# A change to a kernel

A Trainium2 kernel in Tile for eight cores. Each change is traced through the code before it is run; then its result is given, and at the end why.

## The inputs

From the reference program:

~~~python
kernel_name = 'mk_adj_resnorm_d4_adj_128_1f6218'
~~~

The reference program's inputs, by name, type and shape, before any split over the cores:

~~~text
x: bfloat16 [64, 256, 128]
adj: bfloat16 [64, 256, 256]
L0_gnn_W: bfloat16 [256, 128]
L0_gnn_b: bfloat16 [128]
L1_gnn_W_in: bfloat16 [128, 128]
L1_gnn_b_in: bfloat16 [128]
L1_gnn_W_out: bfloat16 [128, 128]
L1_gnn_b_out: bfloat16 [128]
L1_gnn_W_node: bfloat16 [128, 128]
L1_gnn_b_node: bfloat16 [128]
L1_gnn_W_upd: bfloat16 [128, 384]
L1_gnn_b_upd: bfloat16 [128]
L2_gnn_W0: bfloat16 [128, 128]
L2_gnn_b0: bfloat16 [128]
L2_gnn_W1: bfloat16 [128, 128]
L2_gnn_b1: bfloat16 [128]
L2_gnn_W2: bfloat16 [128, 128]
L2_gnn_b2: bfloat16 [128]
L3_gnn_W1: bfloat16 [256, 128]
L3_gnn_b1: bfloat16 [128]
L3_gnn_g1: bfloat16 [128]
L3_gnn_be1: bfloat16 [128]
L3_gnn_W2: bfloat16 [256, 128]
L3_gnn_b2: bfloat16 [128]
L3_gnn_g2: bfloat16 [128]
L3_gnn_be2: bfloat16 [128]
~~~

## The kernel

This version passes the check below. Parts that the changes do not touch are left out, as marked.

~~~python
import numpy as np
import concourse.bass as bass
import concourse.tile as tile
from concourse import mybir
F32 = mybir.dt.float32
F16 = mybir.dt.float16
BF16 = mybir.dt.bfloat16
ALU = mybir.AluOpType
ACTF = mybir.ActivationFunctionType
AX = mybir.AxisListType
P = 128
NB = 8
EPS = 1e-5
BANKS = [[(2 * i, 2, 256)] for i in range(7)] + [
# ... lines 15 to 18 left out
NBK = len(BANKS)
COLS = NBK * 512
def _groups():
    g = [(0, 0, 14, 256)]
    for bi in range(7, NBK):
        off = bi * 512
        for (k0, G, n) in BANKS[bi]:
            g.append((off, k0, G, n))
            off += G * n
        assert off == (bi + 1) * 512
    return g
GROUPS = _groups()
def _segs():
    r = []
    for b2 in range(NBK // 2):
        l, off = [], 0
        for bk in (2 * b2, 2 * b2 + 1):
            for (k0, G, n) in BANKS[bk]:
                if l and l[-1][3] == n and l[-1][1] + l[-1][2] == k0:
                    o_, k_, G_, _ = l.pop()
                    l.append((o_, k_, G_ + G, n))
                else:
                    l.append((off, k0, G, n))
                off += G * n
        r.append(l)
    return r
SEGS = _segs()
def _consts():
    kc = np.zeros(COLS, np.float32)
    ncols = np.zeros(256, np.float32)
    for (off, k0, G, n) in GROUPS:
        kc[off : off + G * n] = np.repeat(513 + k0 + np.arange(G), n)
        ncols[:n] += G
    return kc, ncols
def input_shard_spec():
    return {}
def kernel(tc, ins, outs):
    nc = tc.nc
    out = outs[0]
    pid = nc.partition_id()
    kc_np, ncols_np = _consts()
# ... lines 60 to 70 stand in the diff
        def act(o, i, f=ACTF.Copy, **kw):
            nc.scalar.activation(o, i, f, **kw)
        def ts(o, i, s1, s2, op0, op1=None, eng=None, **kw):
            eng = eng or nc.vector
            if op1 is None:
                eng.tensor_scalar(out=o, in0=i, scalar1=s1, scalar2=s2, op0=op0, **kw)
            else:
                eng.tensor_scalar(out=o, in0=i, scalar1=s1, scalar2=s2, op0=op0, op1=op1, **kw)
        def tt(o, a, b, op, eng=None):
            (eng or nc.vector).tensor_tensor(out=o, in0=a, in1=b, op=op)
        def stt(o, a, s, b, op0, op1):
            nc.vector.scalar_tensor_tensor(out=o, in0=a, scalar=s, in1=b, op0=op0, op1=op1)
        xall = cp.tile([P, NB, 2, P], BF16, name="xall")
        aall = cp.tile([P, NB, 2, 256], BF16, name="aall")
        xv = ins["x"].rearrange("b (p k) d -> p b k d", k=2)
        av = ins["adj"].rearrange("b (p k) j -> p b k j", k=2)
        for b in range(NB):
            nc.sync.dma_start(out=aall[:, b : b + 1, :, :], in_=av[:, bass.ds(pid * NB + b, 1), :, :])
            nc.sync.dma_start(out=xall[:, b : b + 1, :, :], in_=xv[:, bass.ds(pid * NB + b, 1), :, :])
        def const(name, arr, dt, bcast=None):
            arr = np.asarray(arr, np.float32)
            import ml_dtypes
            npdt = {BF16: ml_dtypes.bfloat16, F16: np.float16, F32: np.float32}[dt]
            h = nc.inline_tensor(arr.astype(npdt), name=name)
            shp = list(arr.shape)
            if bcast:
                shp = [bcast] + shp[1:]
            t = cp.tile(shp, dt, name=name)
            src = h[:, :]
            if bcast:
                src = h[:, :].broadcast_to(shp)
            nc.scalar.dma_start(out=t[:], in_=src)
            return t
        eye = np.eye(P)
        id16 = const("id16", eye, F16)
        idbf = const("idbf", eye, BF16)
        idf32 = const("idf32", eye, F32)
        iota = const("iota", np.arange(256)[None], F16, bcast=P)
        ucum = const("ucum", np.triu(np.ones((P, P))) + 512 * eye, F16)
        kcon = const("kcon", kc_np[None], F16, bcast=P)
        c512 = const("c512", np.full((P, P), 512.0), BF16)
# ... lines 112 to 118 stand in the diff
        ecc = const("ecc", ecc_np.reshape(P, -1), F16)
        onesrow = onesb[0:1, :]
        onesrow256 = const("onesrow256", np.ones((1, 512)), BF16)
        def wload(key, shape, view=None):
            t = cp.tile(shape, BF16, name="w_" + key)
            nc.gpsimd.dma_start(out=t[:], in_=view if view is not None else ins[key][:, :])
            return t
        w0 = wload("L0_gnn_W", [P, 2, P], ins["L0_gnn_W"].rearrange("(t d) o -> d t o", t=2))
        win = wload("L1_gnn_W_in", [P, P])
        wout = wload("L1_gnn_W_out", [P, P])
        wnode = wload("L1_gnn_W_node", [P, P])
        wupd = wload("L1_gnn_W_upd", [P, 3 * P])
        l2w0 = wload("L2_gnn_W0", [P, P])
        l2w1 = wload("L2_gnn_W1", [P, P])
        l2w2 = wload("L2_gnn_W2", [P, P])
        l3w1 = wload("L3_gnn_W1", [P, 2, P], ins["L3_gnn_W1"].rearrange("(t d) o -> d t o", t=2))
        l3w2 = wload("L3_gnn_W2", [P, 2, P], ins["L3_gnn_W2"].rearrange("(t d) o -> d t o", t=2))
        def row(key):
            t = cp.tile([1, P], BF16, name="r_" + key)
            nc.gpsimd.dma_start(out=t[:], in_=ins[key][:].unsqueeze(0))
            return t
        def col(key):
            t = cp.tile([P, 1], BF16, name="cb_" + key)
            nc.gpsimd.dma_start(out=t[:], in_=ins[key][:].unsqueeze(1))
            f = cp.tile([P, 1], F32, name="cf_" + key)
            nc.vector.tensor_copy(f[:], t[:])
            return f
        def bcrow(key):
            t = cp.tile([P, P], BF16, name="bb_" + key)
            nc.gpsimd.dma_start(out=t[:], in_=ins[key][:].unsqueeze(0).broadcast_to([P, P]))
            return t
        b0c = col("L0_gnn_b")
        g1c = col("L3_gnn_g1")
        be1c = col("L3_gnn_be1")
        b1row = row("L3_gnn_b1")
        biniorow = cp.tile([1, 2, P], BF16, name="bio")
        nc.gpsimd.dma_start(out=biniorow[:, 0, :], in_=ins["L1_gnn_b_in"][:].unsqueeze(0))
        nc.gpsimd.dma_start(out=biniorow[:, 1, :], in_=ins["L1_gnn_b_out"][:].unsqueeze(0))
        bnoderow = row("L1_gnn_b_node")
        bupdrow = row("L1_gnn_b_upd")
        l2b0row = row("L2_gnn_b0")
        l2b1row = row("L2_gnn_b1")
        l2b2row = row("L2_gnn_b2")
        l3b2row = row("L3_gnn_b2")
        g2b = bcrow("L3_gnn_g2")
# ... lines 164 to 169 stand in the diff
        tt(wpd[:], w0[:, 0, :], w0[:, 1, :], ALU.subtract)
# ... lines 171 to 177 stand in the diff
        nc.vector.tensor_copy(wnodeT[:], psw[:, 256:384])
        nc.vector.tensor_copy(wupdT[:].rearrange("p a b -> p (a b)"), psw[:, 384:768])
        w1c = cp.tile([P, 2, P], F16, name="w1c")
        rs_ = cp.tile([P, 2], F32, name="w1rs")
        nc.vector.tensor_reduce(rs_[:], l3w1[:], AX.X, ALU.add)
        ts(rs_[:], rs_[:], 1.0 / P, None, ALU.mult)
        for t_ in range(2):
            ts(w1c[:, t_, :], l3w1[:, t_, :], rs_[:, t_ : t_ + 1], None, ALU.subtract)
        b1cr = cp.tile([1, P], F16, name="b1cr")
        br = cp.tile([1, 1], F32, name="b1rs")
        nc.vector.tensor_reduce(br[:], b1row[:], AX.X, ALU.add)
        ts(br[:], br[:], 1.0 / P, None, ALU.mult)
        ts(b1cr[:], b1row[:], br[:, 0:1], None, ALU.subtract)
        gb = cp.tile([P, 1], F32, name="gb")
# ... lines 192 to 203 stand in the diff
            for k in range(2):
# ... lines 205 to 216 stand in the diff
            if eng == "act":
                act(o[:], ps[:, 0:256])
# ... lines 219 to 314 stand in the diff
            rng = wp.tile([P, 1], F32, name="rng")
            inv = wp.tile([P, 1], F32, name="inv")
            bq = wp.tile([P, 1], F32, name="bq")
            nc.vector.tensor_reduce(qmin[:], pq[:, 0:256], AX.X, ALU.min)
            nc.vector.tensor_reduce(rng[:], pq[:, 0:256], AX.X, ALU.max)
            tt(rng[:], rng[:], qmin[:], ALU.subtract)
# ... lines 321 to 581 stand in the diff
                for h in range(2):
# ... lines 583 to 606 stand in the diff
~~~

## The check

Each version is built for the chip and then run in the instruction-level simulator with its race detector on. The run must end, and the outputs must be finite and agree with the reference within bounds. A version can fail by a data race, a semaphore race, a deadlock, NaN or inf, wrong values, a read of memory that it has not written, or a refusal by the build. The simulator fills memory that was never written with NaN and refuses most reads of bytes that still belong to an earlier tile. Tile gives a tile its slot at its first write; tiles of one tag take their slots in the order in which the code first writes them, while other ready work may be reordered; a deadlock over slots is found when the kernel is built.

## Change 1, to the kernel above

~~~diff
--- before.py
+++ after.py
@@ -60,11 +60,12 @@
     from contextlib import ExitStack
     with ExitStack() as ctx:
         cp = ctx.enter_context(tc.sbuf_pool(name="consts", bufs=1))
-        wp = ctx.enter_context(tc.sbuf_pool(name="work", bufs=2))
+        wp = ctx.enter_context(tc.sbuf_pool(name="work", bufs=1))
         sp = ctx.enter_context(tc.sbuf_pool(name="sel", bufs=1))
         pbig = ctx.enter_context(tc.psum_pool(name="pbig", bufs=2))
         pu = ctx.enter_context(tc.psum_pool(name="pu", bufs=1))
-        pm = ctx.enter_context(tc.psum_pool(name="pm", bufs=2))
+        pm = ctx.enter_context(tc.psum_pool(name="pm", bufs=1))
+        cur = {"m": "mA"}
         dp = ctx.enter_context(tc.tile_pool(name="dram", bufs=2, space=bass.MemoryType.DRAM))
         def mm(o, l, r, start, stop):
             nc.tensor.matmul(o, l, r, start=start, stop=stop)
@@ -112,7 +113,9 @@
         onesb = const("onesb", np.ones((P, P)), BF16)
         onesh = const("onesh", np.full((P, P), 0.5), F16)
         negi = const("negi", -np.tile(np.arange(256), 2)[None], BF16)
-        nco = const("nco", np.concatenate([ncols_np, np.zeros(256)])[None], BF16)
+        nco = const("nco", np.concatenate([ncols_np, ncols_np])[None], BF16)
+        onesh256 = const("onesh256", np.full((P, 256), 0.5), F16)
+        id16b = const("id16b", np.concatenate([eye, eye], 1), F16)
         ecc_np = np.zeros((P, 2 * NBK, 32))
         for c in range(2 * NBK):
             ecc_np[:, c, c] = 1
@@ -164,6 +167,10 @@
         be2b = bcrow("L3_gnn_be2")
         epsc = cp.tile([P, 1], F32, name="epsc")
         nc.vector.memset(epsc[:], EPS)
+        eps2 = cp.tile([P, 2], F32, name="eps2")
+        nc.vector.memset(eps2[:], EPS)
+        mhalf = cp.tile([P, 2], F32, name="mhalf")
+        nc.vector.memset(mhalf[:], -0.5)
         neg1c = cp.tile([P, 1], F32, name="neg1c")
         nc.vector.memset(neg1c[:], -1.0)
         wpd = cp.tile([P, P], F16, name="wpd")
@@ -171,7 +178,7 @@
         wioT = cp.tile([P, 2, P], BF16, name="wioT")
         wnodeT = cp.tile([P, P], BF16, name="wnodeT")
         wupdT = cp.tile([P, 3, P], BF16, name="wupdT")
-        psw = pm.tile([P, 1024], BF16, name="m", tag="m")
+        psw = pm.tile([P, 1024], BF16, name="m", tag=cur["m"])
         for i, w in enumerate([win[:], wout[:], wnode[:], wupd[:, 0:P], wupd[:, P : 2 * P], wupd[:, 2 * P :]]):
             nc.tensor.transpose(psw[:, i * P : (i + 1) * P], w, idbf[:])
         nc.vector.tensor_copy(wioT[:].rearrange("p a b -> p (a b)"), psw[:, 0:256])
@@ -192,12 +199,20 @@
         act(gb[:], be1c[:], ACTF.Gelu)
         gbb = cp.tile([P, P], BF16, name="gbb")
         ts(gbb[:], onesb[:], gb[:, 0:1], None, ALU.mult)
-        psg = pm.tile([P, 512], F32, name="m", tag="m")
+        psg = pm.tile([P, 512], F32, name="m", tag=cur["m"])
         mm(psg[:, 0:P], gbb[:], l3w2[:, 1, :], True, True)
         gpos = cp.tile([P, P], BF16, name="gpos")
         gneg = cp.tile([1, P], BF16, name="gneg")
         nc.vector.tensor_copy(gpos[:], psg[:, 0:P])
         ts(gneg[:], gpos[0:1, :], -1.0, None, ALU.mult)
+        cnt = {}
+        def nosync(a, b):
+            tc.add_manual_dep(
+                a.ins,
+                b.ins.name,
+                mybir.DependencyInfo(mybir.DependencyClass.NoSync, mybir.DependencyReason.DATA),
+                reason="keep activation tables grouped",
+            )
         def layernorm(o, src, tag):
             st = wp.tile([P, 2, 6], F32, name="st" + tag)
             mv = wp.tile([P, 2, 2], F32, name="mv" + tag)
@@ -205,12 +220,13 @@
                 nc.vector.bn_stats(st[:, k, :], src[:, k, :])
                 nc.vector.bn_aggr(mv[:, k, :], st[:, k, :])
             r = wp.tile([P, 2], F32, name="r" + tag)
-            act(r[:], mv[:, :, 1], ACTF.Ln, bias=epsc[:, 0:1])
-            act(r[:], r[:], ACTF.Exp, scale=-0.5)
+            tt(r[:], mv[:, :, 1], eps2[:], ALU.add, eng=nc.gpsimd)
+            tt(r[:], r[:], mhalf[:], ALU.pow, eng=nc.gpsimd)
+            yield
             for k in range(2):
                 ts(o[:, k, :], src[:, k, :], mv[:, k, 0:1], r[:, k : k + 1], ALU.subtract, ALU.mult)
         def transp2(src, dt, ident, tag, eng="act"):
-            ps = pm.tile([P, 1024], dt, name="m", tag="m")
+            ps = pm.tile([P, 1024], dt, name="m", tag=cur["m"])
             for k in range(2):
                 nc.tensor.transpose(ps[:, k * P : (k + 1) * P], src[:, k, :], ident[:])
             o = wp.tile([P, 256], dt, name=tag)
@@ -219,96 +235,66 @@
             else:
                 nc.vector.tensor_copy(o[:], ps[:, 0:256])
             return o
-        def stage_a(b):
+        def newm(dt=F32):
+            return pm.tile([P, 512 if dt == F32 else 1024], dt, name="m", tag=cur["m"])
+        def flat(t):
+            return t[:].rearrange("p a b -> p (a b)")
+        def flat3(t):
+            return t[:].rearrange("p a b c -> p (a b c)")
+        def stage_a(b, s):
             A = aall[:, b, :, :]
             Aj = A.rearrange("p k (q t) -> p k t q", t=2)
-            s = {}
-            ps = pm.tile([P, 1024], BF16, name="m", tag="m")
+            ps = newm(BF16)
             for jb in range(2):
                 for ib in range(2):
                     c = (jb * 2 + ib) * P
                     nc.tensor.transpose(ps[:, c : c + P], Aj[:, ib, jb, :], idbf[:])
-            AT = wp.tile([P, 2, 256], BF16, name="AT")
-            act(AT[:].rearrange("p a b -> p (a b)"), ps[:, 0:512])
+            AT = wp.tile([P, 2, 256], BF16, name="AT", bufs=3)
+            act(flat(AT), ps[:, 0:512])
             s["AT"] = AT
-            pk = pm.tile([P, 512], F32, name="m", tag="m")
-            pk2 = pm.tile([P, 512], F32, name="m", tag="m")
-            mm(pk[:, 0:512], onesrow, negi[:], True, False)
-            for h in range(2):
-                mm(pk[:, h * 256 : (h + 1) * 256], c512[:], AT[:, h, :], False, h == 1)
+            yield
+            pk2 = newm()
             for ib in range(2):
                 for h in range(2):
                     c = ib * 2 + h
                     mm(pk2[:, c : c + 1], AT[:, h, ib * P : (ib + 1) * P], c512[:, 0:1], True, False)
                     mm(pk2[:, c : c + 1], negi[:, ib * P : (ib + 1) * P], onesrow[:, 0:1], False, True)
-            keyp = wp.tile([P, 4], F32, name="keyp")
-            nc.vector.tensor_copy(keyp[:], pk2[:, 0:4])
+            for ib in range(2):
+                for h in range(2):
+                    mm(pk2[:, 4 + ib : 5 + ib], AT[:, h, ib * P : (ib + 1) * P], onesb[:, 0:1], h == 0, h == 1)
+            keyp = wp.tile([P, 6], F32, name="keyp")
+            nc.vector.tensor_copy(keyp[:], pk2[:, 0:6])
+            yield
+            pk = newm()
+            mm(pk[:, 0:512], onesrow, negi[:], True, False)
+            for h in range(2):
+                mm(pk[:, h * 256 : (h + 1) * 256], c512[:], AT[:, h, :], False, h == 1)
             rank = wp.tile([P, 4], F32, name="rank")
-            junk = wp.tile([P, 256], BF16, name="junk", bufs=1)
-            Pi = wp.tile([P, 2, 2, 256], BF16, name="Pi")
+            junk = wp.tile([P, 256], BF16, name="junk")
+            Pi = wp.tile([P, 2, 2, 256], BF16, name="Pi", bufs=3)
             for ib in range(2):
                 for h in range(2):
                     c = ib * 2 + h
                     ts(junk[:], pk[:, h * 256 : (h + 1) * 256], keyp[:, c : c + 1], None, ALU.is_gt, ALU.add, accum_out=rank[:, c : c + 1])
                     ts(Pi[:, ib, h, :], iota[:], rank[:, c : c + 1], None, ALU.is_equal)
+                yield
             s["Pi"] = Pi
-            pa = pm.tile([P, 512], F32, name="m", tag="m")
+            pa = newm()
             for h in range(2):
                 for ib in range(2):
                     mm(pa[:, h * 256 : (h + 1) * 256], Aj[:, ib, h, :], Pi[:, ib, h, :], ib == 0, ib == 1)
-            ApT = wp.tile([P, 2, 256], BF16, name="ApT")
-            act(ApT[:].rearrange("p a b -> p (a b)"), pa[:])
+            ApT = wp.tile([P, 2, 256], BF16, name="ApT", bufs=3)
+            act(flat(ApT), pa[:])
             s["ApT"] = ApT
-            pc = pm.tile([P, 512], F32, name="m", tag="m")
-            mm(pc[:], ucum[:], ApT[:].rearrange("p a b -> p (a b)"), True, True)
+            yield
+            pc = newm()
+            mm(pc[:], ucum[:], flat(ApT), True, True)
             Cm = wp.tile([P, 2, 256], F16, name="Cm")
-            act(Cm[:].rearrange("p a b -> p (a b)"), pc[:])
-            S = sp.tile([P, 2, COLS], F16, name="S", bufs=2)
-            s["S"] = S
-            for (off, k0, G, n) in GROUPS:
-                o = S[:, :, off : off + G * n].rearrange("p h (k r) -> p h k r", k=G)
-                i0 = Cm[:, :, 0:n].unsqueeze(2).broadcast_to([P, 2, G, n])
-                i1 = kcon[:, off : off + G * n].rearrange("p (k r) -> p k r", k=G).unsqueeze(1).broadcast_to([P, 2, G, n])
-                tt(o, i0, i1, ALU.is_equal)
-            pp = pm.tile([P, 1024], BF16, name="m", tag="m")
-            for h in range(2):
-                for rb in range(2):
-                    for ib in range(2):
-                        c = ((h * 2 + rb) * 2 + ib) * P
-                        nc.tensor.transpose(pp[:, c : c + P], Pi[:, ib, h, rb * P : (rb + 1) * P], idbf[:])
-            PiT = wp.tile([P, 2, 2, 256], BF16, name="PiT")
-            act(PiT[:].rearrange("p a b c -> p (a b c)"), pp[:])
-            s["PiT"] = PiT
-            pd = pm.tile([P, 512], F32, name="m", tag="m")
-            for ib in range(2):
-                for h in range(2):
-                    mm(pd[:, ib : ib + 1], AT[:, h, ib * P : (ib + 1) * P], onesb[:, 0:1], h == 0, h == 1)
-            deg = wp.tile([P, 2], F32, name="deg")
-            pos = wp.tile([P, 2], F32, name="degpos")
-            ts(deg[:], pd[:, 0:2], 1.0, None, ALU.add)
-            ts(pos[:], deg[:], 0.0, None, ALU.is_gt)
-            ts(deg[:], deg[:], 1e-30, None, ALU.max)
-            dinv = wp.tile([P, 2], F32, name="dinv")
-            act(dinv[:], deg[:], ACTF.Ln)
-            act(dinv[:], dinv[:], ACTF.Exp, scale=-0.5)
-            tt(dinv[:], dinv[:], pos[:], ALU.mult)
-            An = wp.tile([P, 2, 256], F16, name="An", bufs=1)
-            for ib in range(2):
-                Anv = An[:, ib, :].rearrange("p (q t) -> p t q", t=2)
-                ts(An[:, ib, :], A[:, ib, :], dinv[:, ib : ib + 1], None, ALU.mult)
-                stt(Anv[:, ib, :], id16[:], dinv[:, ib : ib + 1], Anv[:, ib, :], ALU.mult, ALU.add)
-            pn = pm.tile([P, 1024], F16, name="m", tag="m")
-            Anj = An[:].rearrange("p k (q t) -> p k t q", t=2)
-            for jb in range(2):
-                for ib in range(2):
-                    c = (jb * 2 + ib) * P
-                    nc.tensor.transpose(pn[:, c : c + P], Anj[:, ib, jb, :], id16[:])
-            NAT = wp.tile([P, 2, 256], F16, name="NAT")
-            for jb in range(2):
-                act(NAT[:, jb, :], pn[:, jb * 256 : (jb + 1) * 256], scale=dinv[:, jb : jb + 1])
-            s["NAT"] = NAT
+            act(flat(Cm), pc[:])
+            yield
             xT = transp2(xall[:, b, :, :], BF16, idbf, "xT")
-            pq = pm.tile([P, 512], F32, name="m", tag="m")
+            yield
+            pq = newm()
             mm(pq[:, 0:256], w0[:, 1, :], xT[:], True, True)
             mm(pq[:, 256:512], wpd[:], xT[:], True, True)
             qmin = wp.tile([P, 1], F32, name="qmin")
@@ -321,261 +307,337 @@
             ts(rng[:], rng[:], 1e-30, None, ALU.max)
             nc.vector.reciprocal(inv[:], rng[:])
             tt(bq[:], b0c[:], qmin[:], ALU.add)
-            qs = wp.tile([P, 256], F16, name="qs", bufs=1)
+            yield
+            qs = wp.tile([P, 256], F16, name="qs")
             ts(qs[:], pq[:, 0:256], qmin[:, 0:1], inv[:, 0:1], ALU.subtract, ALU.mult)
-            pb = wp.tile([P, 256], F32, name="pb", bufs=1)
+            pb = wp.tile([P, 256], F32, name="pb")
             act(pb[:], pq[:, 256:512], ACTF.Identity, bias=bq[:, 0:1])
-            pqt = pm.tile([P, 1024], F16, name="m", tag="m")
+            pqt = newm(F16)
             for k in range(2):
                 nc.tensor.transpose(pqt[:, k * P : (k + 1) * P], qs[:, k * P : (k + 1) * P], id16[:])
-            qn = wp.tile([P, 2, P], F16, name="qn", bufs=1)
-            nc.vector.tensor_copy(qn[:].rearrange("p a b -> p (a b)"), pqt[:, 0:256])
+            qn = wp.tile([P, 2, P], F16, name="qn")
+            nc.vector.tensor_copy(flat(qn), pqt[:, 0:256])
+            yield
+            S = sp.tile([P, 2, COLS], F16, name="S", bufs=3)
+            s["S"] = S
+            segs = [(0, 0, 4, 256), (1024, 4, 4, 256), (2048, 8, 4, 256), (3072, 12, 2, 256)] + GROUPS[1:]
+            for (off, k0, G, n) in segs:
+                o = S[:, :, off : off + G * n].rearrange("p h (k r) -> p h k r", k=G)
+                i0 = Cm[:, :, 0:n].unsqueeze(2).broadcast_to([P, 2, G, n])
+                i1 = kcon[:, off : off + G * n].rearrange("p (k r) -> p k r", k=G).unsqueeze(1).broadcast_to([P, 2, G, n])
+                tt(o, i0, i1, ALU.is_equal)
+                yield
             M = wp.tile([P, 2, 256], F16, name="M")
             for h in range(2):
-                acc = wp.tile([P, 2, 256], F16, name="acc")
+                acc = wp.tile([P, 4, 256], F16, name="acc", bufs=2)
                 for b2 in range(NBK // 2):
+                    cur["m"] = "mA"
                     pt = pbig.tile([P, 1024], F32, name="big", tag="big")
                     for e in range(2):
                         c = (b2 * 2 + e) * 512
                         mm(pt[:, e * 512 : (e + 1) * 512], qn[:, h, :], S[:, h, c : c + 512], True, True)
-                    ev = wp.tile([P, 1024], F16, name="mev")
+                    if b2 == 0:
+                        act(flat(acc), pt[:])
+                        yield
+                        continue
+                    ev = wp.tile([P, 1024], F16, name="mev", bufs=2)
                     act(ev[:], pt[:])
-                    for e in range(2):
-                        bk = b2 * 2 + e
-                        off = e * 512
-                        for (k0, G, n) in BANKS[bk]:
-                            v = ev[:, off : off + G * n].rearrange("p (k r) -> p k r", k=G)
-                            off += G * n
-                            if bk == 0:
-                                nc.vector.tensor_copy(acc[:], v)
-                            elif G == 2:
-                                tt(acc[:, :, 0:n], acc[:, :, 0:n], v, ALU.max)
-                            else:
-                                rd = wp.tile([P, 32], F16, name="rd")
-                                nc.vector.tensor_reduce(rd[:, 0:n], v.rearrange("p k r -> p r k"), AX.X, ALU.max)
-                                tt(acc[:, 0, 0:n], acc[:, 0, 0:n], rd[:, 0:n], ALU.max)
+                    for (off, k0, G, n) in SEGS[b2]:
+                        v = ev[:, off : off + G * n].rearrange("p (k r) -> p k r", k=G)
+                        if G <= 4:
+                            tt(acc[:, 0:G, 0:n], acc[:, 0:G, 0:n], v, ALU.max)
+                        else:
+                            rd = wp.tile([P, 32], F16, name="rd", bufs=2)
+                            nc.vector.tensor_reduce(rd[:, 0:n], v.rearrange("p k r -> p r k"), AX.X, ALU.max)
+                            tt(acc[:, 0, 0:n], acc[:, 0, 0:n], rd[:, 0:n], ALU.max)
+                    yield
+                tt(acc[:, 0:2, :], acc[:, 0:2, :], acc[:, 2:4, :], ALU.max)
                 tt(M[:, h, :], acc[:, 0, :], acc[:, 1, :], ALU.max)
-            pmt = pm.tile([P, 1024], F16, name="m", tag="m")
+            yield
+            pp = newm(BF16)
+            for h in range(2):
+                for rb in range(2):
+                    for ib in range(2):
+                        c = ((h * 2 + rb) * 2 + ib) * P
+                        nc.tensor.transpose(pp[:, c : c + P], Pi[:, ib, h, rb * P : (rb + 1) * P], idbf[:])
+            PiT = wp.tile([P, 2, 2, 256], BF16, name="PiT", bufs=3)
+            act(flat3(PiT), pp[:])
+            s["PiT"] = PiT
+            yield
+            deg = wp.tile([P, 2], F32, name="deg")
+            pos = wp.tile([P, 2], F32, name="degpos")
+            ts(deg[:], keyp[:, 4:6], 1.0, None, ALU.add)
+            ts(pos[:], deg[:], 0.0, None, ALU.is_gt)
+            ts(deg[:], deg[:], 1e-30, None, ALU.max)
+            dinv = wp.tile([P, 2], F32, name="dinv")
+            tt(dinv[:], deg[:], mhalf[:], ALU.pow, eng=nc.gpsimd)
+            tt(dinv[:], dinv[:], pos[:], ALU.mult, eng=nc.gpsimd)
+            yield
+            An = wp.tile([P, 2, 256], F16, name="An")
+            for ib in range(2):
+                Anv = An[:, ib, :].rearrange("p (q t) -> p t q", t=2)
+                ts(An[:, ib, :], A[:, ib, :], dinv[:, ib : ib + 1], None, ALU.mult)
+                stt(Anv[:, ib, :], id16[:], dinv[:, ib : ib + 1], Anv[:, ib, :], ALU.mult, ALU.add)
+            pn = newm(F16)
+            Anj = An[:].rearrange("p k (q t) -> p k t q", t=2)
+            for jb in range(2):
+                for ib in range(2):
+                    c = (jb * 2 + ib) * P
+                    nc.tensor.transpose(pn[:, c : c + P], Anj[:, ib, jb, :], id16[:])
+            NAT = wp.tile([P, 2, 256], F16, name="NAT", bufs=2)
+            for jb in range(2):
+                act(NAT[:, jb, :], pn[:, jb * 256 : (jb + 1) * 256], scale=dinv[:, jb : jb + 1])
+            s["NAT"] = NAT
+            yield
+            pmt = newm(F16)
             for h in range(2):
                 for rb in range(2):
                     c = (h * 2 + rb) * P
                     nc.tensor.transpose(pmt[:, c : c + P], M[:, h, rb * P : (rb + 1) * P], id16[:])
-            MT = wp.tile([P, 2, 2, P], F16, name="MT", bufs=1)
-            act(MT[:].rearrange("p a b c -> p (a b c)"), pmt[:, 0:512])
-            pun = pm.tile([P, 512], F32, name="m", tag="m")
+            MT = wp.tile([P, 2, 2, P], F16, name="MT")
+            act(flat3(MT), pmt[:, 0:512])
+            yield
+            pun = newm()
             for h in range(2):
                 for rb in range(2):
                     mm(pun[:, h * 256 : (h + 1) * 256], MT[:, h, rb, :], PiT[:, h, rb, :], rb == 0, rb == 1)
-            hm = wp.tile([P, 256], F32, name="hm", bufs=1)
+            hm = wp.tile([P, 256], F32, name="hm")
             nc.vector.tensor_reduce(hm[:], pun[:].rearrange("p (h r) -> p r h", h=2), AX.X, ALU.max)
+            yield
             stt(hm[:], hm[:], rng[:, 0:1], pb[:], ALU.mult, ALU.add)
-            yT = wp.tile([P, 2, P], F32, name="yT", bufs=1)
-            stt(yT[:].rearrange("p a b -> p (a b)"), hm[:], 0.0, xT[:], ALU.max, ALU.add)
-            py = pm.tile([P, 512], F32, name="m", tag="m")
+            yT = wp.tile([P, 2, P], F32, name="yT")
+            stt(flat(yT), hm[:], 0.0, xT[:], ALU.max, ALU.add)
+            py = newm()
             for k in range(2):
                 nc.tensor.transpose(py[:, k * P : (k + 1) * P], yT[:, k, :], idf32[:])
-            x1 = wp.tile([P, 2, P], F16, name="x1")
-            layernorm(x1[:], py[:, 0:256].rearrange("p (k d) -> p k d", k=2), "a")
+            x1 = wp.tile([P, 2, P], F16, name="x1", bufs=2)
+            yield from layernorm(x1[:], py[:, 0:256].rearrange("p (k d) -> p k d", k=2), "a")
             s["x1"] = x1
-            return s
-        def stage_b(b, s):
+        def stage_b(b, s, after):
             A = aall[:, b, :, :]
             Aj = A.rearrange("p k (q t) -> p k t q", t=2)
             AT, NAT, x1 = s["AT"], s["NAT"], s["x1"]
             x1T = transp2(x1, F16, id16, "x1T")
+            yield
             pt = pbig.tile([P, 1024], F32, name="big", tag="big")
             for k in range(2):
-                mm(pt[:, k * 256 : (k + 1) * 256], x1T[:, k * P : (k + 1) * P], wioT[:].rearrange("p a b -> p (a b)"), True, False)
-                mm(pt[:, k * 256 : (k + 1) * 256], onesrow, biniorow[:].rearrange("p a b -> p (a b)"), False, True)
+                mm(pt[:, k * 256 : (k + 1) * 256], x1T[:, k * P : (k + 1) * P], flat(wioT), True, False)
+                mm(pt[:, k * 256 : (k + 1) * 256], onesrow, flat(biniorow), False, True)
             mm(pt[:, 512:768], wnodeT[:], x1T[:], True, False)
             mm(pt[:, 512:768], bnoderow[:], onesrow256[:, 0:256], False, True)
-            e = wp.tile([P, 768], BF16, name="e1", bufs=1)
-            act(e[:], pt[:, 0:768], ACTF.Exp)
+            e = wp.tile([P, 768], BF16, name="e1")
+            i = nc.scalar.activation(e[:], pt[:, 0:768], ACTF.Exp)
+            if after is not None:
+                nosync(i, after)
             ts(e[:], e[:], 1.0, -1.0, ALU.min, ALU.add)
-            rep = wp.tile([P, 768], BF16, name="rep", bufs=1)
+            rep = wp.tile([P, 768], BF16, name="rep")
             stt(rep[:], pt[:, 0:768], 0.0, e[:], ALU.max, ALU.add)
-            ag = pm.tile([P, 512], F32, name="m", tag="m")
+            yield
+            ag = newm()
             for k in range(2):
                 mm(ag[:, 0:256], rep[:, k * 256 : k * 256 + P], AT[:, k, :], k == 0, k == 1)
             for k in range(2):
                 mm(ag[:, 256:512].rearrange("p (t q) -> p t q", t=2), rep[:, k * 256 + P : k * 256 + 256], Aj[:, k, :, :], k == 0, k == 1)
-            ags = wp.tile([P, 512], BF16, name="ags", bufs=1)
+            ags = wp.tile([P, 512], BF16, name="ags")
             act(ags[:], ag[:])
-            up = pm.tile([P, 512], F32, name="m", tag="m")
+            yield
+            up = newm()
             for k in range(2):
                 o = up[:, k * P : (k + 1) * P]
                 mm(o, ags[:, k * P : (k + 1) * P], wupdT[:, 0, :], True, False)
                 mm(o, rep[:, 512 + k * P : 512 + (k + 1) * P], wupdT[:, 1, :], False, False)
                 mm(o, ags[:, 256 + k * P : 256 + (k + 1) * P], wupdT[:, 2, :], False, False)
                 mm(o, onesrow, bupdrow[:], False, True)
-            th = wp.tile([P, 256], F32, name="th", bufs=1)
+            th = wp.tile([P, 256], F32, name="th")
             act(th[:], up[:, 0:256], ACTF.Tanh)
-            y = wp.tile([P, 2, P], F32, name="y2", bufs=1)
-            tt(y[:].rearrange("p a b -> p (a b)"), th[:], x1[:].rearrange("p a b -> p (a b)"), ALU.add)
+            y = wp.tile([P, 2, P], F32, name="y2")
+            tt(flat(y), th[:], flat(x1), ALU.add)
+            yield
             x2 = wp.tile([P, 2, P], F16, name="x2")
-            layernorm(x2[:], y[:], "b")
+            yield from layernorm(x2[:], y[:], "b")
             x2T = transp2(x2, F16, id16, "x2T")
-            ph = pm.tile([P, 512], F32, name="m", tag="m")
+            yield
+            ph = newm()
             mm(ph[:, 0:256], l2w0[:], x2T[:], True, False)
             mm(ph[:, 0:256], l2b0row[:], onesrow256[:, 0:256], False, True)
-            e2 = wp.tile([P, 256], F16, name="e2", bufs=1)
+            e2 = wp.tile([P, 256], F16, name="e2")
             act(e2[:], ph[:, 0:256], ACTF.Exp)
             ts(e2[:], e2[:], 1.0, None, ALU.min)
             act(e2[:], e2[:], ACTF.Exp, bias=neg1c[:, 0:1])
             ts(e2[:], e2[:], -1.0, None, ALU.add)
-            hT = wp.tile([P, 256], BF16, name="hT", bufs=1)
+            hT = wp.tile([P, 256], BF16, name="hT")
             stt(hT[:], ph[:, 0:256], 0.0, e2[:], ALU.max, ALU.add)
-            t1p = pm.tile([P, 512], F32, name="m", tag="m")
+            yield
+            t1p = newm()
             for k in range(2):
                 mm(t1p[:, k * P : (k + 1) * P], hT[:, k * P : (k + 1) * P], l2w1[:], True, True)
-            t1 = wp.tile([P, 2, P], BF16, name="t1", bufs=1)
-            act(t1[:].rearrange("p a b -> p (a b)"), t1p[:, 0:256])
-            gp = pm.tile([P, 512], F32, name="m", tag="m")
+            t1 = wp.tile([P, 2, P], BF16, name="t1")
+            act(flat(t1), t1p[:, 0:256])
+            yield
+            gp = newm()
             for k in range(2):
                 mm(gp[:, 0:256], t1[:, k, :], NAT[:, k, :], k == 0, False)
             mm(gp[:, 0:256], l2b1row[:], onesrow256[:, 0:256], False, True)
-            e3 = wp.tile([P, 256], F16, name="e3", bufs=1)
+            e3 = wp.tile([P, 256], F16, name="e3")
             act(e3[:], gp[:, 0:256], ACTF.Exp)
             ts(e3[:], e3[:], 1.0, -1.0, ALU.min, ALU.add)
-            h2T = wp.tile([P, 256], BF16, name="h2T", bufs=1)
+            h2T = wp.tile([P, 256], BF16, name="h2T")
             stt(h2T[:], gp[:, 0:256], 0.0, e3[:], ALU.max, ALU.add)
-            t2p = pm.tile([P, 512], F32, name="m", tag="m")
+            yield
+            t2p = newm()
             for k in range(2):
                 mm(t2p[:, k * P : (k + 1) * P], h2T[:, k * P : (k + 1) * P], l2w2[:], True, True)
-            t2 = wp.tile([P, 2, P], BF16, name="t2", bufs=1)
-            act(t2[:].rearrange("p a b -> p (a b)"), t2p[:, 0:256])
-            op = pm.tile([P, 512], F32, name="m", tag="m")
+            t2 = wp.tile([P, 2, P], BF16, name="t2")
+            act(flat(t2), t2p[:, 0:256])
+            yield
+            op = newm()
             for ib in range(2):
                 o = op[:, ib * P : (ib + 1) * P]
                 for k in range(2):
                     mm(o, NAT[:, k, ib * P : (ib + 1) * P], t2[:, k, :], k == 0, False)
                 mm(o, onesrow, l2b2row[:], False, True)
-            y3 = wp.tile([P, 2, P], F32, name="y3", bufs=1)
-            tt(y3[:].rearrange("p a b -> p (a b)"), op[:, 0:256], x2[:].rearrange("p a b -> p (a b)"), ALU.add)
-            x3 = wp.tile([P, 2, P], F16, name="x3")
-            layernorm(x3[:], y3[:], "c")
+            y3 = wp.tile([P, 2, P], F32, name="y3")
+            tt(flat(y3), op[:, 0:256], flat(x2), ALU.add)
+            yield
+            x3 = wp.tile([P, 2, P], F16, name="x3", bufs=2)
+            yield from layernorm(x3[:], y3[:], "c")
             s["x3"] = x3
-        def stage_c(b, s):
-            Pi, PiT, ApT, S, x3 = s["Pi"], s["PiT"], s["ApT"], s["S"], s["x3"]
-            x3T = transp2(x3, F16, id16, "x3T")
-            pp = pm.tile([P, 512], F32, name="m", tag="m")
+            Pi, S = s["Pi"], s["S"]
+            x3T = wp.tile([P, 256], F16, name="x3T", bufs=2)
+            ps = newm(F16)
+            for k in range(2):
+                nc.tensor.transpose(ps[:, k * P : (k + 1) * P], x3[:, k, :], id16[:])
+            act(x3T[:], ps[:, 0:256])
+            s["x3T"] = x3T
+            yield
+            pp = newm()
             for h in range(2):
                 for ib in range(2):
                     mm(pp[:, h * 256 : (h + 1) * 256], x3[:, ib, :], Pi[:, ib, h, :], ib == 0, ib == 1)
             x3P = wp.tile([P, 2, 256], F16, name="x3P")
-            act(x3P[:].rearrange("p a b -> p (a b)"), pp[:])
-            pa = pm.tile([P, 512], F32, name="m", tag="m")
+            act(flat(x3P), pp[:])
+            yield
+            pa = newm()
             for jb in range(2):
                 mm(pa[:, jb * P : (jb + 1) * P], x3T[:, jb * P : (jb + 1) * P], w1c[:, 0, :], True, True)
             mm(pa[:, 256:512], w1c[:, 0, :], x3T[:], True, True)
-            an = wp.tile([P, 2, P], F16, name="an")
-            nc.vector.tensor_copy(an[:].rearrange("p a b -> p (a b)"), pa[:, 0:256])
+            an = wp.tile([P, 2, P], F16, name="an", bufs=2)
+            nc.vector.tensor_copy(flat(an), pa[:, 0:256])
             aT = wp.tile([P, 256], F16, name="aT")
-            nc.vector.tensor_copy(aT[:], pa[:, 256:512])
-            pcn = pm.tile([P, 512], F32, name="m", tag="m")
+            ts(aT[:], pa[:, 256:512], 0.125, None, ALU.mult)
+            s["an"] = an
+            yield
+            pct = newm()
+            mm(pct[:], w1c[:, 1, :], flat(x3P), True, False)
+            mm(pct[:], b1cr[:], onesrow256[:], False, True)
+            cT = wp.tile([P, 512], F16, name="cT")
+            act(cT[:], pct[:], scale=0.125)
+            yield
+            sq = wp.tile([P, 768], F16, name="sq")
+            tt(sq[:, 0:512], cT[:], cT[:], ALU.mult)
+            tt(sq[:, 512:768], aT[:], aT[:], ALU.mult)
+            pv = newm()
+            mm(pv[:], onesh[:], sq[:, 0:512], True, False)
+            for h in range(2):
+                mm(pv[:, h * 256 : (h + 1) * 256], aT[:, h * P : (h + 1) * P], cT[:, h * 256 : (h + 1) * 256], False, False)
+                mm(pv[:, h * 256 : (h + 1) * 256], sq[:, 512 + h * P : 512 + (h + 1) * P], onesh256[:], False, h == 1)
+            lnv = wp.tile([P, 2, 256], F32, name="lnv")
+            ts(flat(lnv), pv[:], EPS, EPS, ALU.add, ALU.max)
+            act(lnv[:], lnv[:], ACTF.Ln)
+            rst = wp.tile([P, 2, 256], F16, name="rst")
+            act(rst[:], lnv[:], ACTF.Exp, scale=-0.5)
+            yield
+            pcn = newm()
             for h in range(2):
                 for rb in range(2):
                     c = (h * 2 + rb) * P
                     mm(pcn[:, c : c + P], x3P[:, h, rb * P : (rb + 1) * P], w1c[:, 1, :], True, False)
                     mm(pcn[:, c : c + P], onesrow, b1cr[:], False, True)
-            cn = wp.tile([P, 2, 2, P], F16, name="cn")
-            act(cn[:].rearrange("p a b c -> p (a b c)"), pcn[:])
-            pct = pm.tile([P, 512], F32, name="m", tag="m")
-            mm(pct[:], w1c[:, 1, :], x3P[:].rearrange("p a b -> p (a b)"), True, False)
-            mm(pct[:], b1cr[:], onesrow256[:], False, True)
-            cT = wp.tile([P, 512], F16, name="cT")
-            act(cT[:], pct[:])
-            cT2 = wp.tile([P, 512], F16, name="cT2", bufs=1)
-            tt(cT2[:], cT[:], cT[:], ALU.mult)
-            na = wp.tile([P, 2], F32, name="na")
-            sq = wp.tile([P, P], F16, name="sqj", bufs=1)
-            for jb in range(2):
-                act(sq[:], an[:, jb, :], ACTF.Square, accum_out=na[:, jb : jb + 1])
-            ts(na[:], na[:], 1.0 / P, EPS, ALU.mult, ALU.add)
-            pv = pm.tile([P, 512], F32, name="m", tag="m")
-            mm(pv[:], onesh[:], cT2[:], True, False)
-            for h in range(2):
-                mm(pv[:, h * 256 : (h + 1) * 256], aT[:, h * P : (h + 1) * P], cT[:, h * 256 : (h + 1) * 256], False, h == 1)
-            lnv = wp.tile([P, 2, 256], F32, name="lnv", bufs=1)
-            for h in range(2):
-                ts(lnv[:, h, :], pv[:, h * 256 : (h + 1) * 256], 2.0 / P, na[:, h : h + 1], ALU.mult, ALU.add)
-            ts(lnv[:], lnv[:], EPS, None, ALU.max)
-            act(lnv[:], lnv[:], ACTF.Ln)
-            rst = wp.tile([P, 2, 256], F16, name="rst")
-            act(rst[:], lnv[:], ACTF.Exp, scale=-0.5)
-            pr = pm.tile([P, 512], F32, name="m", tag="m")
+            cn = wp.tile([P, 2, 2, P], F16, name="cn", bufs=2)
+            act(flat3(cn), pcn[:])
+            s["cn"] = cn
+            yield
+            pr = newm()
             for b2 in range(NBK // 2):
-                Srs = sp.tile([P, 2, 1024], F16, name="Srs", bufs=2)
                 for (off, k0, G, n) in SEGS[b2]:
                     c0 = b2 * 1024 + off
-                    o = Srs[:, :, off : off + G * n].rearrange("p h (k r) -> p h k r", k=G)
-                    i0 = S[:, :, c0 : c0 + G * n].rearrange("p h (k r) -> p h k r", k=G)
+                    o = S[:, :, c0 : c0 + G * n].rearrange("p h (k r) -> p h k r", k=G)
                     i1 = rst[:, :, 0:n].unsqueeze(2).broadcast_to([P, 2, G, n])
-                    tt(o, i0, i1, ALU.mult)
+                    tt(o, o, i1, ALU.mult)
                 for e in range(2):
                     for h in range(2):
                         c = h * NBK + b2 * 2 + e
-                        mm(pr[0:32, :], ecc[:, c * 32 : (c + 1) * 32], Srs[:, h, e * 512 : (e + 1) * 512], (b2, e, h) == (0, 0, 0), (b2, e, h) == (NBK // 2 - 1, 1, 1))
+                        c0 = b2 * 1024 + e * 512
+                        mm(pr[0:32, :], ecc[:, c * 32 : (c + 1) * 32], S[:, h, c0 : c0 + 512], (b2, e, h) == (0, 0, 0), (b2, e, h) == (NBK // 2 - 1, 1, 1))
+                yield
             rsr = wp.tile([32, 512], F16, name="rsr")
             act(rsr[:], pr[0:32, :])
             rsd = dp.tile([2 * NBK, 512], F16, name="rsd")
             nc.sync.dma_start(out=rsd[:, :], in_=rsr[0 : 2 * NBK, :])
-            RSb = sp.tile([P, 2, COLS], F16, name="RSb", bufs=1)
-            for h in range(2):
+            for h in range(2):
+                RSb = sp.tile([P, COLS], F16, name="RSb", bufs=3)
+                s["RSb%d" % h] = RSb
                 nc.sync.dma_start(
-                    out=RSb[:, h, :],
+                    out=RSb[:],
                     in_=rsd[h * NBK : (h + 1) * NBK, :].rearrange("a b -> (a b)").unsqueeze(0).broadcast_to([P, COLS]),
                 )
-            U = pu.tile([P, 2, 512], F32, name="U", tag="U")
-            for h in range(2):
-                mm(U[:, h, :], gneg[:], nco[:], True, False)
-                mm(U[:, h, 0:256], gpos[:], ApT[:, h, :], False, False)
+        def stage_c(b, s):
+            Pi, PiT, ApT, S, x3 = s["Pi"], s["PiT"], s["ApT"], s["S"], s["x3"]
+            an, cn, x3T = s["an"], s["cn"], s["x3T"]
+            U = pu.tile([P, 2, 256], F32, name="U", tag="U")
+            mm(flat(U), gneg[:], nco[:], True, False)
+            mm(flat(U), gpos[:], flat(ApT), False, False)
+            for h in range(2):
+                RSb = s["RSb%d" % h]
                 for b2 in range(NBK // 2):
+                    D = sp.tile([P, 1024], F16, name="D", bufs=3)
+                    D2 = None
+                    deng = nc.gpsimd
+                    for (off, k0, G, n) in SEGS[b2]:
+                        r = RSb[:, b2 * 1024 + off : b2 * 1024 + off + G * n].rearrange("p (k r) -> p k r", k=G)
+                        o = D[:, off : off + G * n].rearrange("p (k r) -> p k r", k=G)
+                        if n > P:
+                            i0 = id16b[:, 0:n]
+                        else:
+                            i0 = id16[:, 0:n]
+                        tt(o, i0.unsqueeze(1).broadcast_to([P, G, n]), r, ALU.mult, eng=deng)
                     pt = pbig.tile([P, 1024], F32, name="big", tag="big")
                     for e in range(2):
                         bk = b2 * 2 + e
                         mm(pt[:, e * 512 : (e + 1) * 512], an[:, h, :], S[:, h, bk * 512 : (bk + 1) * 512], True, False)
                         off = e * 512
-                        last = None
                         todo = []
                         for (k0, G, n) in BANKS[bk]:
                             v = pt[:, off : off + G * n].rearrange("p (k r) -> p k r", k=G)
+                            d = D[:, off : off + G * n].rearrange("p (k r) -> p k r", k=G)
                             off += G * n
                             for rb in range((n + P - 1) // P):
                                 w = min(P, n - rb * P)
-                                todo.append((v[:, :, rb * P : rb * P + w], rb, G, w))
-                        for i, (o, rb, G, w) in enumerate(todo):
-                            mm(o, cn[:, h, rb, :], id16[:, 0:w].unsqueeze(1).broadcast_to([P, G, w]), False, i == len(todo) - 1)
-                    z = wp.tile([P, 1024], F16, name="z", bufs=3)
-                    tt(z[:], pt[:], RSb[:, h, b2 * 1024 : (b2 + 1) * 1024], ALU.mult)
+                                todo.append((v[:, :, rb * P : rb * P + w], rb, d[:, :, rb * P : rb * P + w]))
+                        for i, (o, rb, d) in enumerate(todo):
+                            mm(o, cn[:, h, rb, :], d, False, i == len(todo) - 1)
                     msg = wp.tile([P, 1024], BF16, name="msg", bufs=3)
-                    act(msg[:], z[:], ACTF.Gelu, scale=g1c[:, 0:1], bias=be1c[:, 0:1])
+                    s["gelu"] = nc.scalar.activation(msg[:], pt[:], ACTF.Gelu, scale=g1c[:, 0:1], bias=be1c[:, 0:1])
                     for e in range(2):
                         bk = b2 * 2 + e
                         off = e * 512
                         for (k0, G, n) in BANKS[bk]:
                             v = msg[:, off : off + G * n].rearrange("p (k r) -> p k r", k=G)
                             off += G * n
-                            for g2 in range(0, G, 2):
-                                mm(
-                                    U[:, h, :].rearrange("p (k r) -> p k r", k=2)[:, :, 0:n],
-                                    l3w2[:, 1, :],
-                                    v[:, g2 : g2 + 2, :],
-                                    False,
-                                    bk == NBK - 1 and (k0, g2) == (BANKS[-1][-1][0], G - 2),
-                                )
-            us = wp.tile([P, 2, 256], F32, name="us", bufs=1)
-            act(us[:], U[:, :, 0:256])
-            ub = wp.tile([P, 2, 256], BF16, name="ub", bufs=1)
-            tt(ub[:], U[:, :, 256:512], us[:], ALU.add)
-            put = pm.tile([P, 1024], BF16, name="m", tag="m")
+                            for g2 in range(G):
+                                mm(U[:, h, 0:n], l3w2[:, 1, :], v[:, g2, :], False, h == 1 and bk == NBK - 1 and (k0, g2) == (BANKS[-1][-1][0], G - 1))
+                    yield
+            ub = wp.tile([P, 2, 256], BF16, name="ub")
+            act(ub[:], U[:])
+            put = newm(BF16)
             for h in range(2):
                 for rb in range(2):
                     c = (h * 2 + rb) * P
                     nc.tensor.transpose(put[:, c : c + P], ub[:, h, rb * P : (rb + 1) * P], idbf[:])
-            UT = wp.tile([P, 2, 2, P], BF16, name="UT", bufs=1)
-            act(UT[:].rearrange("p a b c -> p (a b c)"), put[:, 0:512])
-            pf = pm.tile([P, 512], F32, name="m", tag="m")
+            UT = wp.tile([P, 2, 2, P], BF16, name="UT")
+            act(flat3(UT), put[:, 0:512])
+            yield
+            pf = newm()
             for ib in range(2):
                 o = pf[:, ib * P : (ib + 1) * P]
                 mm(o, x3T[:, ib * P : (ib + 1) * P], l3w2[:, 0, :], True, False)
@@ -583,24 +645,44 @@
                     for rb in range(2):
                         mm(o, PiT[:, h, rb, ib * P : (ib + 1) * P], UT[:, h, rb, :], False, False)
                 mm(o, onesrow, l3b2row[:], False, True)
-            f = wp.tile([P, 2, P], F32, name="f", bufs=1)
-            layernorm(f[:], pf[:, 0:256].rearrange("p (k d) -> p k d", k=2), "d")
+            f = wp.tile([P, 2, P], F32, name="f")
+            yield from layernorm(f[:], pf[:, 0:256].rearrange("p (k d) -> p k d", k=2), "d")
             tt(f[:], f[:], g2b[:].unsqueeze(1).broadcast_to([P, 2, P]), ALU.mult, eng=nc.gpsimd)
             tt(f[:], f[:], be2b[:].unsqueeze(1).broadcast_to([P, 2, P]), ALU.add, eng=nc.gpsimd)
             tt(f[:], f[:], x3[:], ALU.add, eng=nc.gpsimd)
-            ob = wp.tile([P, 256], BF16, name="ob")
-            layernorm(ob[:].rearrange("p (k d) -> p k d", k=2), f[:], "e")
-            evt = wp.tile([P, 8, 256], BF16, name="every")
+            yield
+            ob = wp.tile([P, 256], BF16, name="ob", bufs=2)
+            yield from layernorm(ob[:].rearrange("p (k d) -> p k d", k=2), f[:], "e")
+            evt = wp.tile([P, 8, 256], BF16, name="every", bufs=2)
             ev = evt[:]
             with tc.collective(replica_groups=[list(range(8))], shared_outs=[ev], sems=1) as cc:
                 (recv,) = cc.sems
                 inc = cc.remote_dma_broadcast_einops(ev, ob[:], remote_sem=recv, repeat="R p f -> S p R f")
                 cc.wait_inc(recv, inc, acquire=[ev])
-            nc.sync.dma_start(
-                out=out.rearrange("(r b) (p k) d -> b p r (k d)", b=NB, k=2)[b], in_=ev
-            )
-        st = {}
-        for b in range(NB):
-            st[b] = stage_a(b)
-            stage_b(b, st[b])
-            stage_c(b, st[b])
+            nc.sync.dma_start(out=out.rearrange("(r b) (p k) d -> b p r (k d)", b=NB, k=2)[b], in_=ev)
+        NY = {"a": 34, "b": 28, "c": 16}
+        def interleave(gens):
+            pos = {}
+            live = dict(gens)
+            done = {k: 0 for k in live}
+            while live:
+                k = min(live, key=lambda q: done[q] / NY[q])
+                cur["m"] = {"a": "mA", "b": "mB", "c": "mC"}[k]
+                try:
+                    next(live[k])
+                    done[k] += 1
+                except StopIteration:
+                    cnt[k] = done[k]
+                    del live[k]
+        st = {b: {} for b in range(NB)}
+        for t in range(NB + 2):
+            gens = {}
+            if 0 <= t - 2 < NB:
+                gens["c"] = stage_c(t - 2, st[t - 2])
+            if 0 <= t - 1 < NB:
+                after = st[t - 3]["gelu"] if t - 3 >= 0 else None
+                gens["b"] = stage_b(t - 1, st[t - 1], after)
+            if t < NB:
+                gens["a"] = stage_a(t, st[t])
+            interleave(gens)
+        print("yields", cnt)
~~~

### Trace

1. Hunks in order.
   - Pools: `work` and `pm` drop to `bufs=1`; `cur["m"]` names the PSUM tag.
   - Constants: `nco` fills both halves; `onesh256`, `id16b`, `eps2` and `mhalf` are new.
   - Setup tiles use tag `mA`. `nosync` is new. `layernorm` becomes a generator with add and `pow` on GpSimd.
   - Stage a: reordered, with `S` bufs=3, `acc` [P,4,256] and max by `SEGS`.
   - Stage b: takes `after`, and absorbs x3P, an, cT, variance, in-place scaling of `S`, and two `RSb` tiles.
   - Stage c: builds `D` on GpSimd, Gelu reads PSUM, `U` shrinks to [P,2,256].
   - Driver: three stages interleaved over `NB + 2` steps.

2. PSUM banks. `pbig` holds two [P,1024] F32 tiles, 4 banks. `U` is 2×256×4 = 2048 bytes, 1 bank. Tags mA, mB and mC are 1 bank each. The sum is 8 of 8, so it fits exactly.

3. Can one-buffer `m` tiles deadlock?
   - Stage a: `pk2` is emptied by `tensor_copy(keyp[:], pk2[:, 0:6])` before `pk = newm()` is written. `pq` is last read by the `qs` and `pb` lines, both before `pqt`. `py` is last read by layernorm "a" at the end of the stage.
   - Stage b: `ph` ends at `hT`, `gp` at `h2T`, `pv` at `lnv`. `pr` stays open over several yields, and no other mB tile is written until `act(rsr[:], pr[0:32, :])`.
   - Stage c: `put` ends at `UT`, then `pf`.
   - `cur["m"]` is set before each `next`, so a resumed generator gets its own tag. No tile waits on a later tile of its tag.

4. The shared tag `big`, two slots. In each stage a `pt` is filled and evacuated before the next `yield`: by `act(ev...)` or `act(flat(acc)...)`, by `e` and `rep`, or by the Gelu. No `pt` is held across a switch, so the alternating order closes.

5. SBUF lifetimes across steps.
   - At step t, a(t), b(t-1) and c(t-2) run. Tiles written in a and read in c are `ApT`, `PiT` and `S`; each has bufs=3. `AT` and `Pi` (a to b) have 3.
   - a to b: `NAT` and `x1` have 2. b to c: `x3`, `x3T`, `an` and `cn` have 2.
   - `RSb` has 3 slots with two tiles per batch. b0h0 takes slot 0, b0h1 slot 1, b1h0 slot 2, and b1h1 waits for c(0)'s h=0 readers. That is step 2: c's h=0 half ends early in c's order, and b writes `RSb` at its very end. For b2h0, c(0) has ended. No cycle.

6. Does `nosync` close a cycle? At step t, `after = st[t-3]["gelu"]`, the last Gelu of c(t-3), emitted in step t-1. The call gives the new Exp as `a.ins` and the old Gelu as `b.ins.name`. Read as Exp after Gelu, as the name `after` says, both are ScalarE instructions and the order agrees with emission. For t = 1, 2 it is None; at t = 3 it is `st[0]["gelu"]`, set by c(0) in step 2. The key exists.

7. Variance algebra. Before: 2/P·(0.5|c|²+a·c) + |a|²/P + EPS. Now `aT` and `cT` carry 0.125, so products carry 1/64 = 2/128. `pv` sums 0.5|c|², then a·c, then `sq[:, 512 + h * P ...]` against 0.5: the same value. `ts(flat(lnv), pv[:], EPS, EPS, ALU.add, ALU.max)` keeps Ln's input at 1e-5 or more. `rst` is at most about 316, finite in F16. `an` and `cn` come from unscaled products.

8. Moving the normalization into the operands. `tt(o, o, i1, ALU.mult)` scales the one-hot `S`; `ecc` sums it to one value per column; `RSb` broadcasts that. Stage c computes anᵀ(S·rs) + cnᵀ(diag·rs), equal to the old product by `RSb`. For n=256, `id16b` repeats the identity, so block rb picks the right diagonal. A padding column has S=0, hence rs=0, pt=0 and Gelu(be1), the amount that `gneg` and `gpos` correct. S's earlier reader, `qn` against `S` in stage a, finishes before `x1`, on which stage b depends.

9. `U`. One `first_mm` on `flat(U)` covers all 512 columns; every later matmul has start False. The Trainium skill's PSUM page says that accumulation follows set bits, so both halves add. `nco` repeats `ncols_np` because the two halves are now h = 0 and 1; formerly they were pair positions added at the end. `range(G)` adds each g2 once. The sums agree.

10. `pk2` columns 4 and 5: each start clears the bank's bits, but earlier columns are already complete and keep their data. Each pair accumulates without another start between, and `keyp[:, 4:6]` replaces `pd`.

11. Max by `SEGS`. The first trip `act(flat(acc), pt[:])` fills all four rows with banks 0 and 1. The trip b2=1 merges to G=4, n=256, offsets 0..1023, into `acc[:, 0:4, 0:256]`. Two maxima then fold four rows. Could a merged segment have G over 4 and n over 32, overrunning `rd`? The bank lines 15 to 18 are left out, so this cannot be settled here.

12. GpSimd operands. `eps2`, `mhalf`, `mv`, `deg`, `id16`, `id16b`, `RSb` and `D` are all in SBUF, so the no-PSUM rule holds. `mv[:, :, 1]` is a [P,2] strided fp32 read. The skill does not say whether `pow` is accepted in a GpSimd tensor_tensor. `deg` is clamped at 1e-30, so the power is about 1e15, finite. GpSimd pairs work on the same partitions, with Tile's semaphores between.

13. Space. `work` adds up to about 83,488 bytes, constants without `kcon` and `ecc` to about 29,300. `S`, `RSb`, `kcon` and `ecc` depend on NBK: three `S` of 2048·NBK, three `RSb` of 1024·NBK, and 1152·NBK; `D` takes 6144. NBK=8 gives about 202,000 bytes; NBK=10 about 222,700, against about 212,800 after the descriptor scratch. NBK is even, but its value is in the omitted lines. The total cannot be closed, so it stays a real risk of refusal.

14. Collective. `ob` and `evt` keep two buffers explicitly, matching the old pool default, and the wait and acquire lines are unchanged. The DMA out of `ev` still follows the acquire.

15. Weighing. No certain fault stands in the printed lines. The algebra, PSUM groups, slot counts and step order close. The riskiest new access is the in-place write of `S` that stages b and c share; three `S` slots and the dependence through `x1` close it. Open remain the space sum, the `rd` width and the `pow` operand, each of which would show first as a build refusal. The forecast is a pass, with refusal as the main alternative.

Verdict before the run: it passes the check (chance of passing: 64 in 100).

### Result

The version was refused by the build.

~~~text
AssertionError: In a pool, same tags must have the same bufs, align_bytes and offset, but bufs 1 != 2 or align_bytes 32 != 32 or offset None != None for rd
~~~

## Trying a fix

The message says that two tiles share tag `rd` in one pool but ask for 1 and 2 buffers; its `align_bytes` and `offset` pairs are equal. A tile without a tag takes its name. One is stage a's `rd`, `name="rd", bufs=2`. The other is in `layernorm`: `r = wp.tile([P, 2], F32, name="r" + tag)`, which becomes `rd` when stage c passes "d". Before the change both used the pool's default of 2. The change set `work` to `bufs=1` and gave only stage a's tile an explicit 2. A repair can give the two unrelated tiles separate tags. Renaming stage a's tile keeps both buffer counts and unties the slots of two interleaved stages. The other printed `st`, `mv` and `r` names meet no other tile's name.

~~~diff
--- before.py
+++ after.py
@@ -348,5 +348,5 @@
                             tt(acc[:, 0:G, 0:n], acc[:, 0:G, 0:n], v, ALU.max)
                         else:
-                            rd = wp.tile([P, 32], F16, name="rd", bufs=2)
+                            rd = wp.tile([P, 32], F16, name="rdmax", bufs=2)
                             nc.vector.tensor_reduce(rd[:, 0:n], v.rearrange("p k r -> p r k"), AX.X, ALU.max)
                             tt(acc[:, 0, 0:n], acc[:, 0, 0:n], rd[:, 0:n], ALU.max)
~~~

The two tiles now have different tags, so the assertion has nothing to compare. The split adds one small slot, at most 32 bytes per partition after padding. The build stopped at this assertion, so the SBUF total, which rests on the left-out value of NBK, and the acceptance of `pow` on GpSimd are still untested. PSUM stays at 8 banks. Those two are the main risks of a second fault; a pass is more likely. Chance of passing: 80 in 100.

The patched version was refused by the build.

~~~text
ValueError: Not enough space for pool "sel" with 96 kb per partition, max_allocated=0 in MemoryType.SB. There was 86.40625 kb per partition left
Pool allocated at kernel.py:64
~~~

### A second try, on top of the first

The run shows the tag clash gone; a second fault that it hid now shows. Pool `sel` needs 96 KiB, and 86.40625 are left. Three `S` take 6144·NBK bytes, three `RSb` 3072·NBK and three `D` 6144, so 98304 bytes means NBK = 10: 60 + 30 + 6 KiB. The change set it off with a third `S`, the `RSb` halves at `bufs=3` and the `D` tiles. A repair must free 9.59375 KiB. One `RSb` slot is 10 KiB. `S` is held over three steps. An `RSb` half passes from the end of stage b to the next step's stage c. With two slots, each new half reuses the slot of the same half of the batch before, whose readers come earlier in the code.

~~~diff
--- before.py
+++ after.py
@@ -576,5 +576,5 @@
             nc.sync.dma_start(out=rsd[:, :], in_=rsr[0 : 2 * NBK, :])
             for h in range(2):
-                RSb = sp.tile([P, COLS], F16, name="RSb", bufs=3)
+                RSb = sp.tile([P, COLS], F16, name="RSb", bufs=2)
                 s["RSb%d" % h] = RSb
                 nc.sync.dma_start(
~~~

Pool `sel` falls to 86 KiB, under the 86.40625 left. Stage b reaches its `RSb` writes after 24 yields, 24/28 of its course; stage c has by then passed its ten `h` yields, which hold every read of the old halves. The new waits therefore point backwards and cannot close a cycle. The margin is only 416 bytes, and `pow` on GpSimd and the numbers are still unrun. These weigh less than the closed space sum. Chance of passing: 82 in 100.

The patched version passed the check.

The run confirms that distinct tags and two `RSb` slots cure both refusals; the patched version was not run on a chip. It gives up the third `RSb` slot, so each half waits for the previous batch's same half. Correction: "after 24 yields, 24/28" is false; the printed `yield` lines, with `NBK // 2` = 5, give 23. The order still holds: all ten `h` parts of stage c come earlier.

## Why change 1 failed

The rule is the message's own: equal tags in a pool must have equal bufs, align_bytes and offset; here only the bufs differ. In the earlier kernel the collision already stood, but both tiles had the default of 2, so they merely shared slots. The second rule is that a pool, with every tag's slots summed, must fit in what the pools before it leave; the earlier kernel kept two `S` slots and one `RSb` tile. As the build stopped both versions, nothing reached a chip.

The trace in hindsight. Step 1 noted that `work` drops to `bufs=1`, yet no step listed the names in that pool with their bufs. Step 11 examined `rd` only for width, and step 3's tag check stopped at the PSUM tags. Step 15's "No certain fault stands in the printed lines" was false, since both colliding requests and the lowered default are printed. The assumption was that distinct variables have distinct tags. Expanding `"r" + tag` over "a" to "e" gives ra, rb, rc, rd, re, and the fourth meets `name="rd"`.

Step 12's doubt about `pow` and step 11's about width are answered: the patched version keeps both and passes.

Step 13 left space open between NBK=8 and NBK=10. The second refusal settles NBK as 10. The step's own sums then recount to 222,612, near its 222,700 and above the limit of about 212,800, so it had the second fault in hand as a risk. The patched version saves 10,240 bytes, which brings that sum to 212,372.

To carry over. When a pool's default `bufs` changes while some tiles gain an explicit one, expand every computed tile name and compare bufs, align_bytes and offset for each resulting tag in that pool; then sum the slots of every tag against the space left.
